# A change to a kernel

A Trainium2 kernel in raw Bass. Each change is traced through the code before it is run; then its result is given, and at the end why.

## The inputs

From the reference program:

~~~python
kernel_name = 'mk_gnn_resnorm_d4_gnn_r8_4a4dd9'
~~~

The reference program's inputs, by name, type and shape:

~~~text
x: float32 [6250, 128]
src: int32 [106250]
dst: int32 [106250]
edge_attr_64: float32 [106250, 64]
node_vec: float32 [6250]
L0_gnn_Wrel1: float32 [512, 128]
L0_gnn_brel1: float32 [512]
L0_gnn_Wroot1: float32 [512, 128]
L0_gnn_g1: float32 [512]
L0_gnn_b1: float32 [512]
L0_gnn_Wrel2: float32 [512, 512]
L0_gnn_brel2: float32 [512]
L0_gnn_Wroot2: float32 [512, 512]
L0_gnn_g2: float32 [512]
L0_gnn_b2: float32 [512]
L0_gnn_Wcls: float32 [128, 512]
L0_gnn_bcls: float32 [128]
L1_gnn_W1: float32 [128, 128]
L1_gnn_b1: float32 [128]
L1_gnn_W2: float32 [128, 128]
L3_gnn_Wl: float32 [128, 128]
L3_gnn_bl: float32 [128]
L3_gnn_Wr: float32 [128, 128]
L3_gnn_br: float32 [128]
L3_gnn_We: float32 [64, 128]
L3_gnn_att: float32 [4, 32]
L3_gnn_bias_out: float32 [128]
L3_gnn_gn_weight: float32 [128]
L3_gnn_gn_bias: float32 [128]
L3_gnn_gn_mean_scale: float32 [128]
~~~

## The kernel

This version passes the check below. Parts that the changes do not touch are left out, as marked.

~~~python
import concourse.bass as bass
from concourse import mybir
from contextlib import ExitStack
F32 = mybir.dt.float32
BF16 = mybir.dt.bfloat16
I32 = mybir.dt.int32
ALU = mybir.AluOpType
ACT = mybir.ActivationFunctionType
AX = mybir.AxisListType
N = 6250
E = 106250
F = 128
DH = 512
DE = 64
HEADS = 4
C = F // HEADS
FN = F + 1
FH = F + HEADS
P = 128
NT = -(-N // P)
NTP = NT + NT % 2
# ... lines 22 to 25 left out
U = 16
# ... lines 27 to 36 left out
BLK = TURNS3
HJ = HEADS * BLK
LEN = U3 * P
FX = F + 2 * HEADS + DE
# ... lines 41 to 45 left out
EPS = 1e-5
W = 2 * F + 1
def wait(eng, sem, value):
    if isinstance(value, int) and value <= 0:
        return
    eng.wait_ge(sem, value)
def turns(eng, body, n, last=0):
    body(0)
    with eng.Fori(1, n) as it:
        body(it)
class Memory:
    def __init__(self, nc, ctx):
        self.nc, self.ctx, self.sems = nc, ctx, []
# ... lines 59 to 63 left out
    def sb(self, name, shape, dt=F32):
        return self.ctx.enter_context(self.nc.sbuf_tensor(name, shape, dt))
    def bank(self, name):
        return self.ctx.enter_context(self.nc.psum_tensor(name, [P, 512], F32))
    def sem(self, name):
        self.sems.append(self.nc.alloc_semaphore(name))
        return self.sems[-1]
# ... lines 71 to 74 left out
def prepare(nc, g, a):
    with ExitStack() as ctx:
# ... lines 77 to 102 left out
        s_x = m.sem("s_x")
# ... lines 104 to 119 left out
        with nc.Block() as block:
            @block.gpsimd
            def _(p):
# ... lines 123 to 138 left out
                p.affine_select(out=g.ident[:, :], in_=g.ident[:, :], compare_op=ALU.not_equal, fill=1.0,
                                base=0, pattern=[[-1, P]], channel_multiplier=1).then_inc(s_init, 1)
# ... lines 141 to 216 left out
                def link(ins):
                    step(ins)
                    v.wait_ge(s_v, done)
# ... lines 220 to 263 left out
def max_pass(nc, g, tag, table, acc, clear=False):
    with ExitStack() as ctx:
# ... lines 266 to 285 left out
        s_go = m.sem(f"s_go{tag}")
# ... lines 287 to 304 left out
        with nc.Block() as block:
# ... lines 306 to 324 left out
                def body(it):
                    for h in range(2):
                        if not isinstance(it, int):
                            s.wait_ge(s_run, it * NG - NG + 2 * h + 2)
                        rows = g.d0flat[bass.ds(it * (U * P) + h * (U * P // 2), U * P // 2)]
                        s.dma_start(reset[:, h, :], rows.partition_broadcast(P)).then_inc(s_rst[h], 16)
                    if clear:
                        s.dma_start(g.M[bass.ds(it * P, P), 0:NT * P], zero[:, :]).then_inc(s_clear, 16)
# ... lines 333 to 384 left out
                def body(it):
                    for q in range(NG):
                        G = it * NG + q
                        for lag, stage in ((3, select), (1, transposed), (2, back)):
                            if not (isinstance(it, int) and q < lag):
                                stage(G - lag, (q - lag) % NG)
# ... lines 391 to 399 left out
            def _(v):
# ... lines 401 to 421 left out
                def add(G, q, k, T):
                    if k == 0:
                        wait(v, s_sel, G + 1)
                    wait(v, s_acc, G * GS + k)
                    to = acc[:, bass.ds(T[k] * P, P)]
                    v.tensor_tensor(to, to, sel[q % 2][:, k * P:(k + 1) * P], ALU.add).then_inc(s_acc, 1)
# ... lines 428 to 444 left out
                def step(it, q, last=0):
# ... lines 446 to 448 left out
                    at = lambda lag: (G - lag, (q - lag) % NG)
# ... lines 450 to 453 left out
                    if new:
# ... lines 455 to 457 left out
                        T = tiles_of(G, tregs)
# ... lines 459 to 470 left out
                    if new:
# ... lines 472 to 475 left out
                        v.tensor_tensor(nd[:, :], posd[:, :], poss, ALU.subtract).then_inc(s_c, 1)
# ... lines 477 to 488 left out
                    if new:
                        v.wait_ge(s_c, G * NCH + 3)
                        v.reciprocal(wn[:, :], dz[:, :]).then_inc(s_c, 1)
# ... lines 492 to 494 left out
                    if new:
                        v.wait_ge(s_c, G * NCH + 4)
                        v.scalar_tensor_tensor(out=w2[:, q % 2, :], in0=nd[:, :], scalar=0.0, in1=wn[:, :],
                                               op0=ALU.is_equal, op1=ALU.subtract).then_inc(s_c, 1)
                def body(it):
                    for q in range(NG):
                        step(it, q)
# ... lines 502 to 506 left out
        self.sem, self.names = sem, names
    def value(self, it, name, j):
        return it * (2 * len(self.names)) + 2 * self.names.index(name) + j + 1
    def wait(self, eng, it, name, j):
        eng.wait_ge(self.sem, self.value(it, name, j))
class Chain:
    def __init__(self, eng, sem, it, per):
        self.eng, self.sem, self.base, self.per, self.n = eng, sem, it * per, per, 0
    def link(self, ins):
        self.n += 1
        ins.then_inc(self.sem, 1)
        self.eng.wait_ge(self.sem, self.base + self.n)
    def end(self):
        assert self.n == self.per, (self.n, self.per)
def nodes_layernorm(v, ch, x, tmp, mean, var, s_root):
    ch.link(v.tensor_reduce(mean, x, AX.X, ALU.add))
    ch.link(v.tensor_scalar(mean, mean, 1.0 / F, None, ALU.mult))
    ch.link(v.tensor_tensor(x, x, bc_last(mean, F), ALU.subtract))
    ch.link(v.tensor_tensor(tmp, x, x, ALU.mult))
    ch.link(v.tensor_reduce(var, tmp, AX.X, ALU.add))
    ch.link(v.tensor_scalar(var, var, 1.0 / F, EPS, ALU.mult, ALU.add))
    ready = ch.n
    v.wait_ge(s_root, 1)
    ch.link(v.reciprocal(var, var))
    ch.link(v.tensor_tensor(x, x, bc_last(var, F), ALU.mult))
    return ready
def root_of_variance(block, ready, s, var, s_root):
    @block.scalar
    def _(e):
        e.wait_ge(s, ready)
        e.activation(var[:, :], var[:, :], ACT.Sqrt).then_inc(s_root, 1)
HALF_TILES = NTP // 2
HT = -(-ET // NTP)
def layer0(nc, g, a, tag, first, second):
    both = first and second
    with ExitStack() as ctx:
        m = Memory(nc, ctx)
        KD = DH // P
        sb = lambda name, shape: m.sb(name + tag, shape)
# ... lines 546 to 548 left out
        wcls = sb("wcls", [P, KD, F])
        w12 = sb("w12", [P, 2, F])
        vec = {n: sb(n, [P, DH]) for n in ("brel1", "g1", "b1", "brel2", "g2", "b2")}
        vec.update({n: sb(n, [P, F]) for n in ("bcls", "L1b1")})
        xs, xT = sb("xs", [P, 2, F]), sb("xT", [P, 2, P])
        low, finite = sb("low", [P, 2, P]), sb("finite", [P, 2, P])
        agg = sb("agg", [P, 2, P])
        h = [sb(f"h{i}", [P, 2, DH]) for i in range(2)]
        hT = [sb(f"hT{i}", [P, 2, DH]) for i in range(2)]
# ... lines 558 to 564 stand in the diff
        big = [m.bank(f"big{tag}{j}") for j in range(2)]
        small = [m.bank(f"small{tag}{j}") for j in range(2)]
        s_w = m.sem("s_w" + tag)
        s_load = [m.sem(f"s_load{tag}{j}") for j in range(2)]
        s_store = [m.sem(f"s_store{tag}{j}") for j in range(2)]
        s_chain = m.sem("s_chain" + tag)
        if both:
            keyb = g.posb[:, 0:2 * (HT + 2) * P].rearrange("p (i w) -> p i w", i=2)
            equal = g.posb[:, 2 * (HT + 2) * P:2 * (HT + 2) * P + 12 * P].rearrange("p (i w) -> p i w", i=4)
# ... lines 574 to 580 left out
        s_go = m.sem("s_go" + tag)
        pe_names, act_names, dve_names = [], [], []
        if first:
            pe_names += ["xT", "h1", "h1T"]
            act_names += ["xs", "xT", "root1", "h1T"] + ([] if both else ["hr"])
            dve_names += ["agg", "var1", "h1"]
        if second:
            pe_names += ["h2", "h2T", "cls", "yT", "x12"]
            act_names += ["root2", "h2T", "rooty", "yT", "x2"]
            dve_names += ([] if both else ["agg2"]) + ["var2", "h2", "vary", "y", "x12"]
        pe = Events(m.sem("s_pe" + tag), pe_names)
        act = Events(m.sem("s_act" + tag), act_names)
        dve = Events(m.sem("s_dve" + tag), dve_names)
        LINKS = 2 * ((2 + 6) * first + 2 * (second and not both) + (6 + 6 + 1) * second)
# ... lines 595 to 601 left out
        with nc.Block() as block:
            if both:
                @block.gpsimd
                def _(p):
                    def body(it):
                        for i in range(2):
                            p.wait_ge(s_cv, (it * 2 + i + 1) * 4)
                            p.sem_inc(s_go, 1)
                            for k in range(HT):
                                p.indirect_dma_start(out=g.M.rearrange("d s -> (d s)").unsqueeze(1),
                                                     out_offset=bass.IndirectOffsetOnAxis(ap=place[:, i, k:k + 1], axis=0),
                                                     in_=cnt[:, i, k:k + 1], in_offset=None).then_inc(s_put[i], 16)
                    turns(p, body, HALF_TILES)
            @block.sync
            def _(s):
                for to, of in loads:
                    s.dma_start(to, of).then_inc(s_w, 16)
                def body(it):
                    if both:
                        for i in range(2):
                            if not isinstance(it, int):
# ... lines 623 to 625 left out
                    for j in range(2):
                        T = it * 2 + j
                        if first and not both:
                            act.wait(s, it, "h1T", j)
                            s.dma_start(g.hT[bass.ds(T * P, P), :], hT[0][:, j, :]).then_inc(s_store[j], 16)
                            act.wait(s, it, "hr", j)
                            for q in range(KD):
                                s.dma_start(g.hq[q][bass.ds(T * P, P), 0:F], hr[:, j, q * F:(q + 1) * F]
                                            ).then_inc(s_store[j], 16)
                        if second:
                            if not both:
                                if not isinstance(it, int):
                                    pe.wait(s, it - 1, "h2", j)
                                s.dma_start(hT[0][:, j, :], g.hT[bass.ds(T * P, P), :]).then_inc(s_load[j], 16)
# ... lines 640 to 646 stand in the diff
                turns(s, body, HALF_TILES)
                if both:
# ... lines 649 to 656 stand in the diff
                    for j in range(2):
                        dve.wait(s, it, name, j)
                        s.activation(root[:, i, j:j + 1], mv[:, i, j, 1:2], ACT.Sqrt).then_inc(act.sem, 1)
                def body(it):
                    J = range(2)
                    if first:
                        for j in J:
                            s.activation(xs[:, j, :], g.xflat[:, bass.ds((it * 2 + j) * F, F)], ACT.Copy
                                         ).then_inc(act.sem, 1)
                        for j in J:
                            pe.wait(s, it, "xT", j)
                            s.activation(xT[:, j, :], tr[j][:, 0:P], ACT.Copy).then_inc(act.sem, 1)
                        roots(it, "var1", 0)
                        for j in J:
                            pe.wait(s, it, "h1T", j)
                            if not both and not isinstance(it, int):
                                s.wait_ge(s_store[j], it * (16 * (1 + KD)))
                            s.activation(hT[0][:, j, :], tr[j][:, :], ACT.Relu).then_inc(act.sem, 1)
                        if not both:
# ... lines 676 to 678 left out
                    if second:
                        roots(it, "var2", 1)
                        for j in J:
                            pe.wait(s, it, "h2T", j)
                            s.activation(hT[1][:, j, :], tr[j][:, :], ACT.Relu).then_inc(act.sem, 1)
                        roots(it, "vary", 2)
                        for j in J:
                            pe.wait(s, it, "yT", j)
# ... lines 687 to 695 stand in the diff
                t.wait_ge(s_w, 16 * len(loads))
                def body(it):
                    J = range(2)
                    later = not isinstance(it, int)
                    if first:
                        for j in J:
                            act.wait(t, it, "xs", j)
                            if later and not both:
# ... lines 704 to 716 left out
                    if second:
                        for j in J:
                            if both:
# ... lines 720 to 723 left out
                            for k in range(KD):
                                ins = t.matmul(big[j][:, :], hT[0][:, j, k * P:(k + 1) * P], wroot2[:, k, :],
                                               start=k == 0, stop=both and k == KD - 1)
                            if not both:
# ... lines 728 to 736 left out
                        for j in J:
                            act.wait(t, it, "h2T", j)
                            if later:
                                act.wait(t, it - 1, "x2", j)
# ... lines 741 to 753 left out
            def _(v):
                v.wait_ge(s_w, 16 * len(loads))
                def body(it):
# ... lines 757 to 759 left out
                    def count(n):
                        if not both:
                            return
                        for c in range(counted[0], counted[0] + n):
# ... lines 764 to 773 left out
                            if k == HT - 1:
# ... lines 775 to 777 left out
                                at = bass.ds((it * 2 + i) * HT, HT)
# ... lines 779 to 781 left out
                                v.tensor_tensor(move[:, :], move[:, :], g.other[:, at], ALU.bitwise_and).then_inc(s_cv, 1)
                                v.wait_ge(s_cv, (it * 2 + i) * 4 + 3)
                                v.tensor_tensor(place[:, i, :], g.place[:, at], move[:, :], ALU.bitwise_xor).then_inc(s_cv, 1)
                        counted[0] += n
                    def stats(j, i, x):
                        ch.link(v.bn_stats(st[:, i, j, :], x))
                        v.sem_inc(s_go, 1)
                        ch.link(v.bn_aggr(mv[:, i, j, :], st[:, i, j, :]))
                        v.tensor_scalar(mv[:, i, j, 1:2], mv[:, i, j, 1:2], EPS, None, ALU.add).then_inc(dve.sem, 1)
                    def norm(j, i, x, root_of):
                        act.wait(v, it, root_of, j)
                        ch.link(v.reciprocal(mv[:, i, j, 1:2], root[:, i, j:j + 1]))
                        ch.link(v.tensor_scalar(x, x, mv[:, i, j, 0:1], mv[:, i, j, 1:2], ALU.subtract, ALU.mult))
# ... lines 795 to 806 left out
                    if first:
                        for j in J:
                            part = g.accT[:, bass.ds((it * 2 + j) * P, P)]
# ... lines 810 to 812 left out
                            v.tensor_tensor(agg[:, j, :], finite[:, j, :], part, ALU.mult).then_inc(dve.sem, 1)
                        affine(0, "h1", ("brel1", "g1", "b1"), "root1")
                    if second:
# ... lines 816 to 837 left out
                        for j in J:
                            pe.wait(v, it, "x12", j)
                            to = g.yflat[:, bass.ds((it * 2 + j) * F, F)]
# ... lines 841 to 852 left out
            def _(v):
                v.memset(half[:, :, :], 0.5).then_inc(s_half, 1)
            @block.sync
            def _(s):
                s.wait_ge(s_half, 1)
                for q in range(DH // F):
                    s.dma_start(g.hq[q][:, F:2 * F].rearrange("(t p) f -> p t f", p=P), half[:, :, :]).then_inc(s_out, 16)
                    s.dma_start(g.hq[q][0:N, 2 * F:2 * F + 1], a["node_vec"].unsqueeze(1)).then_inc(s_out, 16)
                s.wait_ge(s_out, 32 * (DH // F))
# ... lines 862 to 866 left out
            def _(s):
                s.dma_start(g.agg2[q, :, :], g.accT).then_inc(s_k, 16)
                s.wait_ge(s_k, 16)
def all_have_equal(nc, g):
    CH = 512
# ... lines 872 to 897 left out
            def _(t):
                for c, (lo, n) in enumerate(chunks):
                    t.wait_ge(s_v, max(1, c))
                    t.matmul(shown[c % 2][:, 0:n], g.ones[:, :], high[:, lo:lo + n], start=True, stop=True
                             ).then_inc(s_t, 1)
def sum_pass(nc, g, tag, table, acc):
    with ExitStack() as ctx:
# ... lines 905 to 909 left out
        s_idx, s_go = m.sem(f"s_idx{tag}"), m.sem(f"s_go{tag}")
# ... lines 911 to 914 left out
        with nc.Block() as block:
# ... lines 916 to 947 left out
            def _(v):
# ... lines 949 to 955 left out
                def add(G, q):
                    v.load(regs, g.T[0:1, bass.ds(G * GS, GS)])
                    T = [v.snap(r, min_val=0, max_val=NT - 1) for r in regs]
                    wait(v, s_sel, G + 1)
                    for k in range(GS):
                        wait(v, s_acc, G * GS + k)
                        to = acc[:, bass.ds(T[k] * FN, FN)]
# ... lines 963 to 978 left out
def finish1(nc, g, tag):
    with ExitStack() as ctx:
        m = Memory(nc, ctx)
        mean, var = m.sb("mean1" + tag, [P, NTP]), m.sb("var1" + tag, [P, NTP])
        acc = g.acc[:, :].rearrange("p (t f) -> p t f", f=FN)
        s, s_root = m.sem("s_fin1" + tag), m.sem("s_root1" + tag)
# ... lines 985 to 987 left out
            def _(v):
                ch = Chain(v, s, 0, 0)
                ch.link(v.tensor_copy(g.deg[:, :], acc[:, :, F]))
                ch.link(v.tensor_tensor(g.y[:, :, :], g.y[:, :, :], bc_last(g.deg[:, :], F), ALU.mult))
                ch.link(v.tensor_tensor(g.xflat, g.xflat, g.yflat, ALU.add))
                ch.link(v.tensor_tensor(g.x[:, :, :], g.x[:, :, :], acc[:, :, 0:F], ALU.add))
                ready.append(nodes_layernorm(v, ch, g.x[:, :, :], g.y[:, :, :], mean[:, :], var[:, :], s_root))
            root_of_variance(block, ready[0], s, var, s_root)
CHAINS = 8
def scatter_pass(nc, g):
    HP = U * P // 2
    with ExitStack() as ctx:
# ... lines 1000 to 1008 left out
        before = m.sb("before2", [P, GS])
# ... lines 1010 to 1027 left out
        s_add = [m.sem(f"s_add2{i}") for i in range(CHAINS)]
        s_go = m.sem("s_go2")
        LK = 4
        with nc.Block() as block:
            @block.gpsimd
            def _(p):
# ... lines 1034 to 1036 left out
                p.affine_select(out=lower[:, :], in_=lower[:, :], compare_op=ALU.is_gt, fill=0.0,
                                base=0, pattern=[[-1, P]], channel_multiplier=1).then_inc(s_ini, 1)
# ... lines 1039 to 1058 left out
            def _(s):
# ... lines 1060 to 1062 left out
                def body(it):
                    for h in range(2):
                        if not isinstance(it, int):
                            s.wait_ge(s_same, it * NG - NG + 2 * h + 2)
                        at = bass.ds(it * (U * P) + h * HP, HP)
                        s.dma_start(dstb[:, h, :], g.drelflat[at].partition_broadcast(P)).then_inc(s_b[h], 16)
                        s.dma_start(srcb[:, h, :], g.srcflat[at].partition_broadcast(P)).then_inc(s_b[h], 16)
# ... lines 1070 to 1076 left out
                def body(it):
                    for q in range(NG):
                        G = it * NG + q
                        wait(s, s_v, G + 1)
                        wait(s, s_s, G - 1)
                        s.activation(val[:, q % 2, :], vps[q % 2][:, :], ACT.Copy).then_inc(s_vc, 1)
                        if not (isinstance(it, int) and q < 1):
                            sums(G - 1, (q - 1) % NG)
# ... lines 1085 to 1087 left out
            def _(t):
# ... lines 1089 to 1097 left out
                def body(it):
                    for q in range(NG):
                        G = it * NG + q
                        t.load(regs, g.T[0:1, bass.ds(G * GS, GS)])
                        T = [t.snap(r, min_val=0, max_val=NT - 1) for r in regs]
# ... lines 1103 to 1113 left out
            def _(v):
# ... lines 1115 to 1117 left out
                def body(it):
                    for q in range(NG):
# ... lines 1120 to 1141 left out
                        v.tensor_scalar(far[:, :], srcs, spare[:, :], -1.0, ALU.subtract, ALU.mult).then_inc(s_c, 1)
# ... lines 1143 to 1150 left out
def add_sums(nc, g):
    with ExitStack() as ctx:
        m = Memory(nc, ctx)
        part = [m.sb(f"part{i}", [P, NTP, F]) for i in range(2)]
        s, s_ld = m.sem("s_fin2g"), [m.sem(f"s_ld2{i}") for i in range(2)]
        with nc.Block() as block:
            @block.sync
            def _(y):
                for c in range(CHAINS):
                    wait(y, s, c - 1)
                    y.dma_start(part[c % 2][:, :, :], g.sums[c][0:NP, :].rearrange("(t p) f -> p t f", p=P)
                                ).then_inc(s_ld[c % 2], 16)
            @block.vector
            def _(v):
                ch = Chain(v, s, 0, 0)
                for c in range(CHAINS):
                    v.wait_ge(s_ld[c % 2], 16 * (c // 2 + 1))
                    ch.link(v.tensor_tensor(g.x[:, :, :], g.x[:, :, :], part[c % 2][:, :, :], ALU.add))
def dense_tables(nc, g, a):
    with ExitStack() as ctx:
# ... lines 1171 to 1182 left out
        first, after = m.sb("first_t", [P, KB]), m.sb("after_t", [P, KB])
# ... lines 1184 to 1188 left out
        s_ini, s_ld = m.sem("s_init_t"), m.sem("s_ldt")
# ... lines 1190 to 1192 left out
        with nc.Block() as block:
            @block.gpsimd
            def _(p):
# ... lines 1196 to 1200 left out
                p.iota(spare[:, :], [[P, KB * P]], base=0, channel_multiplier=1).then_inc(s_ini, 1)
                p.memset(g.earlier[:, :], EARLIER).then_inc(s_ini, 1)
                p.wait_ge(s_ini, 7)
                p.affine_select(out=g.earlier[:, :], in_=g.earlier[:, :], compare_op=ALU.is_gt, fill=1.0,
                                base=P, pattern=[[-1, 3 * P]], channel_multiplier=1).then_inc(s_ini, 1)
            @block.sync
            def _(s):
                s.wait_ge(s_ini, 4)
                for to, name in ((dst_i, "dst"), (src_i, "src")):
                    s.dma_start(to[:, 0:ET // P, :], a[name][0:full * P].rearrange("(b p e) -> p b e", p=P, e=P)).then_inc(s_ld, 16)
                    s.dma_start(to[0:EF - full, ET // P, :],
                                a[name][full * P:EF * P].rearrange("(p e) -> p e", e=P)).then_inc(s_ld, 16)
                    s.dma_start(to[EF - full:EF - full + 1, ET // P, 0:EREM], a[name][EF * P:E].unsqueeze(0)).then_inc(s_ld, 16)
                s.dma_start(next_i[:, 0:ET // P], a["dst"][P:(full + 1) * P].rearrange("(b p e) -> p b e", p=P, e=P)[:, :, 0]
                            ).then_inc(s_ld, 16)
                s.dma_start(next_i[0:EF - full - 1, ET // P:ET // P + 1],
                            a["dst"][(full + 1) * P:EF * P].rearrange("(p e) -> p e", e=P)[:, 0:1]).then_inc(s_ld, 16)
                s.dma_start(next_i[EF - full - 1:EF - full, ET // P:ET // P + 1],
                            a["dst"][EF * P:EF * P + 1].unsqueeze(0)).then_inc(s_ld, 16)
# ... lines 1220 to 1225 left out
            def _(t):
                t.wait_ge(s_v, 16)
                i = 0
                for b in range(KB):
                    for of in (key, src_f, dst_f):
                        wait(t, s_cp, i - 1)
                        t.transpose(tr[i % 2][:, 0:P], of[:, b, :], g.ident[:, :]).then_inc(s_tr, 1)
                        i += 1
                t.matmul(badp[:, 0:1], g.ones[:, :], bad[:, :], start=True, stop=True).then_inc(s_bad, 1)
            @block.vector
            def _(v):
                ch = Chain(v, s_v, 0, 0)
                v.wait_ge(s_ld, 16 * 9)
# ... lines 1239 to 1247 left out
                ch.link(v.tensor_scalar(pad[:, :, :], dst_f[:, :, :], float(N), None, ALU.is_ge))
                ch.link(v.scalar_tensor_tensor(out=key[:, :, :], in0=pad[:, :, :], scalar=float(1 << 23), in1=key[:, :, :],
                                               op0=ALU.mult, op1=ALU.add))
                ch.link(v.tensor_scalar(first[:, :], dst_f[:, :, 0], float(N), None, ALU.min))
                ch.link(v.tensor_tensor(whole[:, :], first[:, :], dst_f[:, :, P - 1], ALU.is_equal))
                ch.link(v.tensor_scalar(after[:, :], next_i[:, :], float(N), None, ALU.min))
                ch.link(v.tensor_tensor(wide[:, :], after[:, :], first[:, :], ALU.subtract))
# ... lines 1255 to 1258 left out
                assert ch.n == 16
                i = 0
                for b in range(KB):
                    for to in (g.keycol[:, b * P:(b + 1) * P], cols_i[:, 0, b * P:(b + 1) * P], cols_i[:, 1, b * P:(b + 1) * P]):
                        v.wait_ge(s_tr, i + 1)
                        v.tensor_copy(to, tr[i % 2][:, 0:P]).then_inc(s_cp, 1)
                        i += 1
                v.wait_ge(s_cp, i)
                ch.link(v.tensor_scalar(mask[:, :], cols_i[:, 1, :], NT * P, -1, ALU.is_ge, ALU.mult))
                ch.link(v.tensor_scalar(cols_i[:, 1, :], cols_i[:, 1, :], 13, None, ALU.arith_shift_left))
                ch.link(v.tensor_tensor(g.place[:, :], cols_i[:, 0, :], cols_i[:, 1, :], ALU.bitwise_or))
                ch.link(v.tensor_scalar(spare_row[:, :], spare_row[:, :], 13, None, ALU.arith_shift_left))
                ch.link(v.tensor_tensor(spare[:, :], spare[:, :], spare_row[:, :], ALU.bitwise_or))
                ch.link(v.tensor_tensor(g.other[:, :], g.place[:, :], spare[:, :], ALU.bitwise_xor))
                ch.link(v.tensor_tensor(mask[:, :], mask[:, :], g.other[:, :], ALU.bitwise_and))
                ch.link(v.tensor_tensor(g.place[:, :], g.place[:, :], mask[:, :], ALU.bitwise_xor))
# ... lines 1275 to 1280 stand in the diff
    PAIRS = CH // 2
    assert NT == WC * CH + 1 and CH == 2 * PAIRS
    with ExitStack() as ctx:
        m = Memory(nc, ctx)
        x3 = m.sb("x3d", [P, NT, 3, F], BF16)
        part = 7
        rest = m.sb("restd", [P, 2, part, F])
        mat = m.sb("matd", [P, 2, NT, WC * P], BF16)
        ps = [m.bank(f"psd{i}") for i in range(4)]
        s_x, s_ld, s_pe, s_add = m.sem("s_xd"), [m.sem(f"s_ldd{i}") for i in range(2)], m.sem("s_ped"), m.sem("s_addd")
        tmp = m.sb("tmpd", [P, 4, F])
        with nc.Block() as block:
            @block.sync
            def _(s):
                def load(c, b, w):
                    s.dma_start(mat[:, b, :, 0:w * P],
                                g.M[0:NT * P, bass.ds(c * (WC * P), w * P)].rearrange("(t p) s -> p t s", p=P)
                                ).then_inc(s_ld[b], 16)
                def body(it):
                    for b in range(2):
                        wait(s, s_pe, (it * 2 + b - 1) * WC)
                        load(it * 2 + b, b, WC)
                load(0, 0, WC)
                load(1, 1, WC)
                with s.Fori(1, PAIRS) as it:
                    for b in range(2):
                        s.wait_ge(s_pe, (it * 2 + b - 1) * WC)
                        load(it * 2 + b, b, WC)
                s.wait_ge(s_pe, (CH - 1) * WC)
                load(CH, 0, 1)
            @block.tensor
            def _(t):
                t.wait_ge(s_x, 4 * NT // part)
                def tile(S, b, k):
                    wait(t, s_add, S - 3)
                    for T in range(NT):
                        ins = t.matmul(ps[k][:, 0:3 * F], mat[:, b, T, k * P:(k + 1) * P],
                                       x3[:, T, :, :].rearrange("p i f -> p (i f)"), start=T == 0, stop=T == NT - 1)
                    ins.then_inc(s_pe, 1)
                def body(it):
                    for b in range(2):
                        t.wait_ge(s_ld[b], 16 * (it + 1))
                        for k in range(WC):
                            tile((it * 2 + b) * WC + k, b, k)
                turns(t, body, PAIRS)
                t.wait_ge(s_ld[0], 16 * (PAIRS + 1))
                tile(CH * WC, 0, 0)
            @block.vector
            def _(v):
                n = 0
                def link(ins):
                    nonlocal n
                    ins.then_inc(s_x, 1)
                    n += 1
                for c in range(NT // part):
                    at = slice(c * part, (c + 1) * part)
                    r = rest[:, c % 2, :, :]
                    link(v.tensor_copy(x3[:, at, 0, :], g.x[:, at, :]))
                    v.wait_ge(s_x, n)
                    link(v.tensor_tensor(r, g.x[:, at, :], x3[:, at, 0, :], ALU.subtract))
                    v.wait_ge(s_x, n)
                    link(v.tensor_copy(x3[:, at, 1, :], r))
                    v.wait_ge(s_x, n)
                    link(v.tensor_tensor(x3[:, at, 2, :], r, x3[:, at, 1, :], ALU.subtract))
                v.wait_ge(s_x, n)
                assert n == 4 * NT // part
                def add(S, k):
                    to = g.xflat[:, bass.ds(S * F, F)]
                    v.wait_ge(s_pe, S + 1)
                    v.tensor_tensor(tmp[:, k, :], to, ps[k][:, 0:F], ALU.add).then_inc(s_x, 1)
                    v.wait_ge(s_x, S * 2 + 4 * NT // part + 1)
                    v.tensor_tensor(tmp[:, k, :], tmp[:, k, :], ps[k][:, F:2 * F], ALU.add).then_inc(s_x, 1)
                    v.wait_ge(s_x, S * 2 + 4 * NT // part + 2)
                    v.tensor_tensor(to, tmp[:, k, :], ps[k][:, 2 * F:3 * F], ALU.add).then_inc(s_add, 1)
                def body(it):
                    for i in range(2 * WC):
                        add(it * (2 * WC) + i, i % WC)
                turns(v, body, PAIRS)
                add(CH * WC, 0)
def finish2(nc, g):
    with ExitStack() as ctx:
        m = Memory(nc, ctx)
        mean, var = m.sb("mean2", [P, NTP]), m.sb("var2", [P, NTP])
        tmp = m.sb("tmp2", [P, NTP, F])
        ready, s_root, s_fin = [], m.sem("s_root2"), m.sem("s_fin2")
        with nc.Block() as block:
            @block.vector
            def _(v):
                ch = Chain(v, s_fin, 0, 0)
                ready.append(nodes_layernorm(v, ch, g.x[:, :, :], tmp[:, :, :], mean[:, :], var[:, :], s_root))
            root_of_variance(block, ready[0], s_fin, var, s_root)
def layer3_nodes(nc, g, a):
    with ExitStack() as ctx:
# ... lines 1374 to 1378 left out
        xr, rest = m.sb("xr3w", [P, 2, F]), m.sb("rest3", [P, 2, F])
# ... lines 1380 to 1382 left out
        s_store = [m.sem(f"s_store3{j}") for j in range(2)]
        pe = Events(m.sem("s_pe3"), ["xT", "lr"])
        act = Events(m.sem("s_act3"), ["xs", "xT"])
        dve = Events(m.sem("s_dve3"), ["xl", "xr", "hi", "rest", "mid", "lo"])
        with nc.Block() as block:
            @block.sync
            def _(s):
# ... lines 1390 to 1392 left out
                def body(it):
                    for j in range(2):
                        dve.wait(s, it, "xl", j)
                        s.dma_start(g.xl_rows[bass.ds((it * 2 + j) * P, P), :], xl[:, j, :]).then_inc(s_store[j], 16)
                    for j in range(2):
                        dve.wait(s, it, "xr", j)
                        s.dma_start(g.xr_rows[bass.ds((it * 2 + j) * P, P), :], xr[:, j, :]).then_inc(s_store[j], 16)
                turns(s, body, HALF_TILES)
                for j in range(2):
                    s.wait_ge(s_store[j], 32 * HALF_TILES)
            @block.scalar
            def _(s):
                def body(it):
                    for j in range(2):
                        if not isinstance(it, int):
                            pe.wait(s, it - 1, "xT", j)
                        s.activation(xs[:, j, :], g.xflat[:, bass.ds((it * 2 + j) * F, F)], ACT.Copy).then_inc(act.sem, 1)
                    for j in range(2):
                        pe.wait(s, it, "xT", j)
                        s.activation(xT[:, j, :], tr[j][:, 0:P], ACT.Copy).then_inc(act.sem, 1)
                turns(s, body, HALF_TILES)
# ... lines 1414 to 1428 left out
            def _(v):
                v.wait_ge(s_w, 64)
                def part(it, j, i):
# ... lines 1432 to 1454 left out
def score_pass(nc, g, a):
    HP = 2 * GS * P
    with ExitStack() as ctx:
# ... lines 1458 to 1481 left out
        s_go = m.sem("s_go3")
# ... lines 1483 to 1485 left out
        with nc.Block() as block:
# ... lines 1487 to 1549 left out
            def _(t):
                regs = [t.alloc_register(f"v3{j}") for j in range(GS)]
                def body(it):
                    for q in range(NG3):
                        G, c, b = it * NG3 + q, q % NG, q % 2
                        t.load(regs, g.T[0:1, bass.ds(G * GS, GS)])
                        T = [t.snap(r, min_val=0, max_val=NT - 1) for r in regs]
# ... lines 1557 to 1568 left out
            def _(v):
# ... lines 1570 to 1574 left out
                def heads(it, q):
                    G = it * NG3 + q
                    wait(v, s_w, G + 1)
                    to = g.score[:, :].rearrange("p (c h j) -> p c h j", h=HEADS, j=BLK)[:, GS * q:GS * (q + 1), :, bass.ds(it, 1)]
# ... lines 1579 to 1606 left out
                def body(it):
                    for q in range(NG3):
                        step(it, q)
                turns(v, body, TURNS3)
                step(TURNS3, 0, False)
def segment_weights(nc, g):
    with ExitStack() as ctx:
# ... lines 1614 to 1616 left out
        S = m.sb("S6", [HJ, LEN])
# ... lines 1618 to 1627 left out
        small = m.bank("small6")
# ... lines 1629 to 1637 left out
        with nc.Block() as block:
            @block.vector
            def _(v):
# ... lines 1641 to 1680 left out
                for b in range(Q):
                    part = slice(b * 4 * P, (b + 1) * 4 * P)
# ... lines 1683 to 1691 left out
            def _(s):
                for h in range(HEADS):
                    s.dma_start(reset[h * BLK:(h + 1) * BLK, 0:LEN],
                                g.d0row[0:SPX, :].rearrange("(j c) e -> j (c e)", c=U3)).then_inc(s_rst, 16)
# ... lines 1696 to 1734 left out
def self_loops(nc, g, a):
    with ExitStack() as ctx:
# ... lines 1737 to 1745 left out
        s_c, s_x, s_e = m.sem("s_cl"), m.sem("s_xln"), m.sem("s_el")
        pe = Events(m.sem("s_pel"), ["lT", "z"])
        act = Events(m.sem("s_actl"), ["ls", "lT", "z"])
        LINKS = 13
        s_go = m.sem("s_gol")
        acc = g.out[:, :].rearrange("p (t f) -> p t f", f=FX)
        with nc.Block() as block:
            @block.sync
            def _(s):
                s.dma_start(xl[:, :, :], g.xl_rows.rearrange("(t p) f -> p t f", p=P)).then_inc(s_x, 16)
                s.dma_start(xr[:, :, :], g.xr_rows.rearrange("(t p) f -> p t f", p=P)).then_inc(s_x, 16)
# ... lines 1757 to 1786 left out
            def _(v):
                ch = Chain(v, s_c, 0, 0)
                deg = g.deg[:, :]
# ... lines 1790 to 1809 left out
def weighted_pass(nc, g, a):
    with ExitStack() as ctx:
# ... lines 1812 to 1827 left out
        with nc.Block() as block:
            @block.sync
            def _(s):
                def body(it):
                    for q in range(NG3):
                        G, c = it * NG3 + q, q % NG
                        wait(s, s_val, G - NG + 1)
                        s.dma_start(rows[:, c, :].rearrange("p (k f) -> p k f", k=GS),
                                    g.rows[bass.ds(G * GS, GS), :, :].rearrange("k e f -> e k f")).then_inc(s_r[c], 16)
                turns(s, body, TURNS3)
# ... lines 1838 to 1879 left out
            def _(v):
# ... lines 1881 to 1883 left out
                def add(G, q):
                    v.load(regs, g.T[0:1, bass.ds(G * GS, GS)])
                    T = [v.snap(r, min_val=0, max_val=NT - 1) for r in regs]
                    wait(v, s_o, G + 1)
                    for k in range(GS):
                        wait(v, s_out, G * GS + k)
                        to = g.out[:, bass.ds(T[k] * FX, FX)]
                        v.tensor_tensor(to, to, ops[q % 2][k // 2][:, (k % 2) * FX:(k % 2 + 1) * FX], ALU.add
                                        ).then_inc(s_out, 1)
                def body(it):
                    for q in range(NG3):
                        G, c = it * NG3 + q, q % NG
                        wait(v, s_o, G - NG + 1)
                        v.tensor_tensor(hot[:, c, :, :], bc_mid(g.iota_n[:, :], GS),
                                        bc_last(g.drel[:, bass.ds(G * GS, GS)], P), ALU.is_equal).then_inc(s_hot, 1)
                        if not (isinstance(it, int) and q < 2):
                            add(G - 2, (q - 2) % NG)
# ... lines 1901 to 1903 left out
def finish3(nc, g, a):
    with ExitStack() as ctx:
# ... lines 1906 to 1916 left out
        s, s_w, s_root, s_sum, s_groot = m.sem("s5"), m.sem("s_w5"), m.sem("s_root5"), m.sem("s_sum5"), m.sem("s_gr5")
        ready = []
        with nc.Block() as block:
            @block.sync
            def _(e):
                e.dma_start(xl[:, :, :], g.xl_rows.rearrange("(t p) f -> p t f", p=P)).then_inc(s_w, 16)
                for n in names:
                    e.dma_start(vec[n][:, :], a["L3_gnn_" + n].partition_broadcast(P)).then_inc(s_w, 16)
            @block.vector
            def _(v):
# ... lines 1927 to 1929 left out
                acc = g.out[:, :].rearrange("p (t f) -> p t f", f=FX)
# ... lines 1931 to 1965 left out
            def _(t):
                for i, (bank, rows) in enumerate(((mp, out[:, :]), (vp, sqf))):
                    t.wait_ge(s, ready[i])
                    for T in range(NT):
                        w = g.valid if T == NT - 1 else g.ones
                        ins = t.matmul(bank[:, 0:F], w[:, :], rows[:, T * F:(T + 1) * F], start=T == 0, stop=T == NT - 1)
                    ins.then_inc(s_sum, 1)
            @block.scalar
            def _(e):
                e.wait_ge(s, ready[2])
                e.activation(scale[:, :], scale[:, :], ACT.Sqrt).then_inc(s_groot, 1)
                e.wait_ge(s, ready[3])
                e.activation(var[:, :], var[:, :], ACT.Sqrt).then_inc(s_root, 1)
# ... lines 1979 to 1986 left out
            def _(s):
                s.dma_start(g.We[:, :], a["L3_gnn_We"][:, :]).then_inc(s_w, 16)
                s.dma_start(g.att[:, :], a["L3_gnn_att"].rearrange("h c -> (h c)").partition_broadcast(P)).then_inc(s_w, 16)
                s.wait_ge(s_w, 32)
# ... lines 1991 to 2007 left out
def build(nc, a, out):
# ... lines 2009 to 2021 left out
    g.x2 = dram("x2", (NP, F))
    g.sums = [dram(f"sums{c}", (NP + P, F)) for c in range(CHAINS)]
    g.M = dram("edge_counts", (TURNS * P, PITCH), BF16)
# ... lines 2025 to 2028 left out
    with ExitStack() as ctx:
        ctx.enter_context(nc.allow_non_contiguous_dma(reason="columns of positions and node tiles, a few thousand words"))
# ... lines 2031 to 2034 left out
        g.T = m.sb("T", [1, SPX], I32)
# ... lines 2036 to 2042 left out
        g.deg = m.sb("deg", [P, NTP])
        g.x = m.sb("x_nodes", [P, NTP, F])
        g.xflat = g.x[:, :, :].rearrange("p t f -> p (t f)")
        with ExitStack() as c12:
            m12 = Memory(nc, c12)
            g.acc = m12.sb("acc", [P, NTP * FN])
            g.accT = g.acc[:, 0:NP]
            g.y = m12.sb("y_nodes", [P, NTP, F])
            g.yflat = g.y[:, :, :].rearrange("p t f -> p (t f)")
            with ExitStack() as c0:
                m0 = Memory(nc, c0)
# ... lines 2054 to 2057 left out
                with ExitStack() as cp:
                    g.posb = Memory(nc, cp).sb("posb", [P, NP])
                    prepare(nc, g, a)
                    dense_tables(nc, g, a)
                    max_pass(nc, g, "a", g.xp[0:N, :], g.accT, True)
                    all_have_equal(nc, g)
                    lack = nc.values_load(g.lack[0:1, 0:1], min_val=0, max_val=N + 2 * KB * P)
                    with nc.If(lack > 0):
                        nc.all_engine_barrier()
                        layer0(nc, g, a, "f", True, False)
                        general_tables(nc, g, a)
                        for q in range(DH // F):
                            max_pass(nc, g, f"q{q}", g.hq[q][0:N, :], g.accT)
                            keep_agg2(nc, g, q)
                        layer0(nc, g, a, "s", False, True)
                        sum_pass(nc, g, "1g", g.x2[0:N, :], g.acc[:, :])
                        finish1(nc, g, "g")
                        scatter_pass(nc, g)
                        add_sums(nc, g)
# ... lines 2077 to 2084 stand in the diff
        store(nc, g, out)
def store(nc, g, out):
    with ExitStack() as ctx:
        s_o = Memory(nc, ctx).sem("s_stored")
        with nc.Block() as block:
            @block.sync
            def _(s):
                s.dma_start(out[0:(NT - 1) * P, :].rearrange("(t p) f -> p t f", p=P), g.x[:, 0:NT - 1, :]).then_inc(s_o, 16)
                s.dma_start(out[(NT - 1) * P:N, :], g.x[0:N - (NT - 1) * P, NT - 1, :]).then_inc(s_o, 16)
                s.wait_ge(s_o, 32)
def kernel(**inputs):
# ... lines 2096 to 2102 left out
    for name, v in inputs.items():
        v = np.asarray(v)
        if name in transposed:
            v, name = v.T, transposed[name]
# ... lines 2107 to 2117 left out
    out = nc.dram_tensor("out", (N, F), F32, kind="ExternalOutput").ap()
# ... lines 2119 to 2121 left out
~~~

## The check

Each version is built for the chip and then run in the instruction-level simulator with its race detector on. The run must end, and the outputs must be finite and agree with the reference within bounds. A version can fail by a data race, a semaphore race, a deadlock, NaN or inf, wrong values, a read of memory that it has not written, or a refusal by the build. The simulator fills memory that was never written with NaN and refuses most reads of bytes that still belong to an earlier tile. The race detector takes semaphore waits and drains, with what follows from them, as order. Queue order serves between TensorE's matmuls and transposes, except in the row-tile case below; on another engine it does not order a compute instruction's write after an earlier compute instruction's read, whatever the distance. It also counts as data races, when nothing orders them, two engines on one PSUM bank and 32-partition quadrant, reads included; two matmuls from different row tiles of one tiling mode into one bank and quadrant; and two Pool instructions in which different Q7 cores both read or both write the same 16 partitions, the cores being counted from each operand's start partition. A wait on an engine's compute instruction covers its earlier compute instructions. Most reads of SBUF or PSUM bytes last written under another tensor's name are refused, padding included.

## Change 1, to the kernel above

~~~diff
--- before.py
+++ after.py
@@ -558,7 +558,7 @@
         hr = sb("hr", [P, 2, DH])
         agg2, low2 = sb("agg2", [P, 2, DH]), sb("low2", [P, 2, DH])
         y, yT = sb("y", [P, 2, F]), sb("yT", [P, 2, P])
-        x2 = sb("x2", [P, 2, F])
+        x2 = None if both else sb("x2", [P, 2, F])
         st, mv = sb("st", [P, 3, 2, 6]), sb("mv", [P, 3, 2, 2])
         root = sb("root", [P, 3, 2])
         tr = [m.bank(f"tr{tag}{j}") for j in range(2)]
@@ -640,7 +640,7 @@
                                 s.dma_start(agg2[:, j, :].rearrange("p (q n) -> p q n", q=KD),
                                             g.agg2[:, :, bass.ds(T * P, P)].rearrange("q p n -> p q n")
                                             ).then_inc(s_load[j], 16)
-                    if second:
+                    if second and not both:
                         for j in range(2):
                             act.wait(s, it, "x2", j)
                             s.dma_start(g.x2[bass.ds((it * 2 + j) * P, P), :], x2[:, j, :]).then_inc(s_store[j], 16)
@@ -649,8 +649,9 @@
                     for i in range(2):
                         s.wait_ge(s_put[i], 16 * HT * HALF_TILES)
                 per = 16 * HALF_TILES * (1 if second else 1 + KD)
-                for j in range(2):
-                    s.wait_ge(s_store[j], per)
+                if not both:
+                    for j in range(2):
+                        s.wait_ge(s_store[j], per)
             @block.scalar
             def _(s):
                 def roots(it, name, i):
@@ -687,9 +688,13 @@
                             s.activation(yT[:, j, :], tr[j][:, 0:P], ACT.Copy).then_inc(act.sem, 1)
                         for j in J:
                             dve.wait(s, it, "x12", j)
-                            if not isinstance(it, int):
-                                s.wait_ge(s_store[j], it * 16)
-                            s.activation(x2[:, j, :], small[j][:, F:2 * F], ACT.Copy).then_inc(act.sem, 1)
+                            if both:
+                                to = g.accT[:, bass.ds((it * 2 + j) * P, P)]
+                            else:
+                                to = x2[:, j, :]
+                                if not isinstance(it, int):
+                                    s.wait_ge(s_store[j], it * 16)
+                            s.activation(to, small[j][:, F:2 * F], ACT.Copy).then_inc(act.sem, 1)
                 turns(s, body, HALF_TILES)
             @block.tensor
             def _(t):
@@ -1275,6 +1280,120 @@
                 ch.link(v.tensor_tensor(g.other[:, :], g.place[:, :], spare[:, :], ALU.bitwise_xor))
                 v.wait_ge(s_bad, 1)
                 v.tensor_copy(g.bad[:, :], badp[:, 0:1])
+def dense_sum(nc, g):
+    WC = 2
+    CH = NT // WC
+    PAIRS = CH // 2
+    assert NT == WC * CH + 1 and CH == 2 * PAIRS
+    BANKS = 2 * WC
+    with ExitStack() as ctx:
+        m = Memory(nc, ctx)
+        x2 = g.acc[:, 0:NT * F].rearrange("p (t f) -> p t f", f=F)
+        x3 = m.sb("x3s", [P, NT, 3 * F + 2], BF16)
+        part = 7
+        rest = m.sb("rests", [P, 2, part, F])
+        mat = m.sb("mats", [P, 2, NT, WC * P], BF16)
+        tmp = m.sb("tmps", [P, BANKS, F])
+        st, mv = m.sb("sts", [P, BANKS, 6]), m.sb("mvs", [P, BANKS, 2])
+        root = m.sb("roots", [P, BANKS])
+        ps = [m.bank(f"pss{i}") for i in range(BANKS)]
+        s_ld = [m.sem(f"s_lds{i}") for i in range(2)]
+        s_x, s_pe, s_add = m.sem("s_xs"), m.sem("s_pes"), m.sem("s_adds")
+        s_var, s_root, s_chain = m.sem("s_vars"), m.sem("s_roots"), m.sem("s_chains")
+        SPLIT = 4 * NT // part + 1
+        with nc.Block() as block:
+            @block.sync
+            def _(s):
+                for c in range(CH + 1):
+                    w = min(WC, NT - c * WC)
+                    wait(s, s_pe, (c - 1) * WC)
+                    s.dma_start(mat[:, c % 2, :, 0:w * P], g.M[c * WC * P:(c * WC + w) * P, 0:NT * P], transpose=True
+                                ).then_inc(s_ld[c % 2], 16)
+            @block.tensor
+            def _(t):
+                t.wait_ge(s_x, SPLIT)
+                def tile(S, b, k):
+                    wait(t, s_add, S - BANKS + 1)
+                    for T in range(NT):
+                        ins = t.matmul(ps[b * WC + k][:, 0:3 * F + 1], mat[:, b, T, k * P:(k + 1) * P],
+                                       x3[:, T, 0:3 * F + 1], start=T == 0, stop=T == NT - 1)
+                    ins.then_inc(s_pe, 1)
+                def body(it):
+                    for b in range(2):
+                        t.wait_ge(s_ld[b], 16 * (it + 1))
+                        for k in range(WC):
+                            tile((it * 2 + b) * WC + k, b, k)
+                turns(t, body, PAIRS)
+                t.wait_ge(s_ld[0], 16 * (PAIRS + 1))
+                tile(CH * WC, 0, 0)
+            @block.scalar
+            def _(e):
+                def one(S, i):
+                    e.wait_ge(s_var, S + 1)
+                    e.activation(root[:, i:i + 1], mv[:, i, 1:2], ACT.Sqrt).then_inc(s_root, 1)
+                def body(it):
+                    for i in range(BANKS):
+                        one(it * BANKS + i, i)
+                turns(e, body, PAIRS)
+                one(PAIRS * BANKS, 0)
+            @block.vector
+            def _(v):
+                n = 0
+                def link(ins):
+                    nonlocal n
+                    ins.then_inc(s_x, 1)
+                    n += 1
+                link(v.memset(x3[:, :, 3 * F:3 * F + 1], 1.0))
+                for c in range(NT // part):
+                    at = slice(c * part, (c + 1) * part)
+                    r = rest[:, c % 2, :, :]
+                    hi, mid, lo = (x3[:, at, i * F:(i + 1) * F] for i in range(3))
+                    link(v.tensor_copy(hi, x2[:, at, :]))
+                    v.wait_ge(s_x, n)
+                    link(v.tensor_tensor(r, x2[:, at, :], hi, ALU.subtract))
+                    v.wait_ge(s_x, n)
+                    link(v.tensor_copy(mid, r))
+                    v.wait_ge(s_x, n)
+                    link(v.tensor_tensor(lo, r, mid, ALU.subtract))
+                v.wait_ge(s_x, n)
+                assert n == SPLIT
+                LINKS = 8
+                def add(ch, S, i):
+                    to, of = g.xflat[:, bass.ds(S * F, F)], g.yflat[:, bass.ds(S * F, F)]
+                    v.wait_ge(s_pe, S + 1)
+                    v.tensor_copy(g.deg[:, bass.ds(S, 1)], ps[i][:, 3 * F:3 * F + 1]).then_inc(s_chain, 1)
+                    ch.n += 1
+                    ch.link(v.tensor_tensor(tmp[:, i, :], to, ps[i][:, 0:F], ALU.add))
+                    ch.link(v.tensor_tensor(tmp[:, i, :], tmp[:, i, :], ps[i][:, F:2 * F], ALU.add))
+                    v.tensor_tensor(tmp[:, i, :], tmp[:, i, :], ps[i][:, 2 * F:3 * F], ALU.add).then_inc(s_add, 1)
+                    v.wait_ge(s_add, S + 1)
+                    ch.link(v.scalar_tensor_tensor(out=to, in0=of, scalar=g.deg[:, bass.ds(S, 1)], in1=tmp[:, i, :],
+                                                   op0=ALU.mult, op1=ALU.add))
+                    ch.link(v.bn_stats(st[:, i, :], to))
+                    ch.link(v.bn_aggr(mv[:, i, :], st[:, i, :]))
+                    v.tensor_scalar(mv[:, i, 1:2], mv[:, i, 1:2], EPS, None, ALU.add).then_inc(s_var, 1)
+                def norm(ch, S, i):
+                    to = g.xflat[:, bass.ds(S * F, F)]
+                    v.wait_ge(s_root, S + 1)
+                    ch.link(v.reciprocal(mv[:, i, 1:2], root[:, i:i + 1]))
+                    ch.link(v.tensor_scalar(to, to, mv[:, i, 0:1], mv[:, i, 1:2], ALU.subtract, ALU.mult))
+                def body(it):
+                    ch = Chain(v, s_chain, it, BANKS * LINKS)
+                    if isinstance(it, int):
+                        ch.base, ch.n = -2, 2
+                    else:
+                        ch.base = it * (BANKS * LINKS) - 2
+                    for i in range(BANKS):
+                        S = it * BANKS + i
+                        if i or not isinstance(it, int):
+                            norm(ch, S - 1, (i - 1) % BANKS)
+                        add(ch, S, i)
+                turns(v, body, PAIRS)
+                ch = Chain(v, s_chain, 0, 0)
+                ch.base = PAIRS * BANKS * LINKS - 2
+                norm(ch, CH * WC - 1, BANKS - 1)
+                add(ch, CH * WC, 0)
+                norm(ch, CH * WC, 0)
 def dense_pass(nc, g):
     WC = 4
     CH = NT // WC
@@ -2077,8 +2196,9 @@
                     with nc.Else():
                         nc.all_engine_barrier()
                         layer0(nc, g, a, "b", True, True)
-                        sum_pass(nc, g, "1", g.x2[0:N, :], g.acc[:, :])
-                        finish1(nc, g, "")
+                        cp.close()
+                        c0.close()
+                        dense_sum(nc, g)
         dense_pass(nc, g)
         finish2(nc, g)
         layer3(nc, g, a)
~~~

### Trace

1. Hunks, in order.
   - `x2` in `layer0` becomes `None` when `both`.
   - The sync store of `x2` to `g.x2` is kept only for `second and not both`.
   - The final `s_store` waits are skipped when `both`.
   - The ACT copy of `small[j][:, F:2 * F]` goes to `g.accT` tile `it*2+j` when `both`, without the store wait.
   - New `dense_sum`: transposing loads of `g.M` into `mats`, 385-column matmuls into four banks, DVE adds and norm, writes to `g.deg` and `g.xflat`, semaphores `s_lds`, `s_xs`, `s_pes`, `s_adds`, `s_vars`, `s_roots`, `s_chains`.
   - In `build`, the Else branch closes `cp` and `c0` and calls `dense_sum` in place of `sum_pass` and `finish1`.

2. Does the ACT write into `g.accT` race with the DVE read `part = g.accT[...]`? For tile 0, DVE reads part in `agg`, later increments `x12`, and ACT does `dve.wait(s, it, "x12", j)` before its write. A wait covers earlier DVE instructions. Tile T is read only in its own trip, so trips 0, 12 and 24 behave alike. It closes on the `x12` wait.

3. Are any stores left without a wait? With `both`, the `h1T`/`hr` stores carry `first and not both`, and the `x2` store is now gated too, so `s_store` is never incremented and never waited on. PE still waits on `act` `"x2"`, which is still incremented once per j. The `s_put` waits stay, so the counts in `g.M` have landed.

4. Constants: NT = 49, NTP = 50, WC = 2, CH = 24, PAIRS = 12. The assert gives 49 = 2*24+1 and 24 = 2*12. `SPLIT` = 4*7+1 = 29, and the links are one memset plus 7*4, so 29.

5. Loads. Chunk c waits for `s_pe >= (c-1)*2`. Chunk 2 reuses slot 0 once `s_pe` is 2, when chunk 0's two tiles are done. Chunk 24 has w = 1, slot 0, and waits for 46, the end of chunk 22. PE waits `s_ld[b] >= 16*(it+1)`, and finally 208 on slot 0, which has received 13 loads. Two loads of one semaphore are never in flight together. The slots close.

6. Orientation and legality. `g.place` combines dst shifted by 13 with src, so `g.M` is [dst, src]. The sum over sources needs source on partitions and destination in columns, which a transpose of `g.M[c*256:..., 0:6272]` gives, with source index t*128+p. The dtype is 2-byte, the destination is SBUF, the issuer is SP, and partitions are a multiple of 16. The Trainium skill's DMA page allows these. The 3-D destination's handling by the builder is not printed. Only SP issues transposes in this block.

7. PSUM. 385 fp32 columns are 1540 bytes, within a 2048-byte bank. Bank `b*2+k` equals S mod 4, matching DVE's i. Tile 4 waits `s_add >= 1`; tile 48 waits 45, raised by S = 44, the previous user of bank 0. DVE's copy of column 384 into `g.deg` precedes its `s_add` increment, so it is covered. PE and DVE stay on different banks.

8. Does the chain count agree? One `add` gives six `s_chain` increments, one `norm` two. Trip 0 has 4*6+3*2 = 30; base -2 with n starting at 2 ends at wait 30. Trip 1 has base 30 and adds 32, to 62. After trip 11 the value is 30+11*32 = 382, and the tail base is 384-2 = 382. It closes.

9. The statistics. `mv` is read by ACT after `s_var >= S+1`, and DVE's reciprocal waits `s_root >= S+1`. `root` column i is overwritten for S+4 only after DVE has passed the link on its reciprocal. The third add into `tmp` raises `s_add` and is waited on before the `scalar_tensor_tensor`. All are ordered.

10. First-write check on operands. `x3` columns 0 to 384 are written; column 385 is never read. `x2` covers 49 tiles of `g.acc`, all written by ACT in `layer0`. `mats` is filled by each load over the columns used. Tile 49 of `g.x` keeps `layer0`'s value, not normalised again but written, since `layer0` runs 25 trips of two tiles.

11. What about `g.deg`? It is `m.sb("deg", [P, NTP])`, 50 columns. The removed `finish1` wrote `tensor_copy(g.deg[:, :], acc[:, :, F])`, all 50. The new writer is `g.deg[:, bass.ds(S, 1)]` with S from 0 to 11*4+3 = 47, then 48. Column 49 has no writer on the Else path. Does a reader touch it? `self_loops` takes `deg = g.deg[:, :]`, the whole width, beside `xl[:, :, :]` loaded from `xl_rows` as `(t p)`, which `layer3_nodes` stores in 2*25 = 50 tiles. The arithmetic on `deg` is in omitted lines, but the slice is full width. No printed line initialises `g.deg`, and with the old full copy none was needed. The column is therefore read while never written.

12. Space and closing. `dense_sum` takes 37828+7168+50176+2048 bytes plus small tiles, about 97.4 KB, beside `acc` and `y` (51.4 KB). That is about 1.6 KB above what `dense_pass` needs alone (147.2 KB) in its own phase, where `acc` and `y` are gone. `layer0` with `posb` and c0 still open does not bound it in printed bytes, and the total cannot be formed. `cp` closes before `c0`, in stack order, and the later exits find them empty.

13. Weighing. The semaphores, banks and copies close. The transposed destination's layout and dynamic scalar pointer rest on unprinted builder behaviour. The firmest fault is column 49 of `g.deg`, lost with `finish1` and read through `g.deg[:, :]` in `self_loops`, on every schedule. The forecast is a refusal over a read of never-written memory, with NaN as its other possible face.

Verdict before the run: it reads memory that it has not written, or goes out of bounds (chance of passing: 30 in 100).

### Result

The version was refused by the build.

~~~text
ValueError: Tensor name 'sts' already used (TensorDebugInfo(tensor_name='sts', format='NHCW', shape=VecI64([128, 3, 2, 6])))
  line 2239, in kernel: build(nc, aps, out)
  line 2201, in build: dense_sum(nc, g)
  line 1297, in dense_sum: st, mv = m.sb("sts", [P, BANKS, 6]), m.sb("mvs", [P, BANKS, 2])
  line 65, in sb: return self.ctx.enter_context(self.nc.sbuf_tensor(name, shape, dt))
~~~

## Trying a fix

The message says that the tensor name `sts` is taken, by a tensor of shape [128, 3, 2, 6]. `layer0`'s `sb` appends its tag to each name, and `build` calls it with tag "s" in the If branch, so `sb("st", [P, 3, 2, 6])` registers `sts` first. The added line `st, mv = m.sb("sts", ...)` in `dense_sum` asks for it again. Leaving a context does not free the name. The same tag makes `mvs`, `roots`, `s_pes` and `s_chains`, all repeated in `dense_sum`. A repair needs a suffix that no `layer0` tag forms; renaming the new function's own objects leaves the older code alone. Step 11's separate finding, column 49 of `g.deg` without a printed writer on the Else path, is mended with a memset, since `finish1` used to write all 50 columns.

~~~diff
--- before.py
+++ after.py
@@ -1290,15 +1290,15 @@
         m = Memory(nc, ctx)
         x2 = g.acc[:, 0:NT * F].rearrange("p (t f) -> p t f", f=F)
-        x3 = m.sb("x3s", [P, NT, 3 * F + 2], BF16)
+        x3 = m.sb("x3_sum", [P, NT, 3 * F + 2], BF16)
         part = 7
-        rest = m.sb("rests", [P, 2, part, F])
-        mat = m.sb("mats", [P, 2, NT, WC * P], BF16)
-        tmp = m.sb("tmps", [P, BANKS, F])
-        st, mv = m.sb("sts", [P, BANKS, 6]), m.sb("mvs", [P, BANKS, 2])
-        root = m.sb("roots", [P, BANKS])
-        ps = [m.bank(f"pss{i}") for i in range(BANKS)]
-        s_ld = [m.sem(f"s_lds{i}") for i in range(2)]
-        s_x, s_pe, s_add = m.sem("s_xs"), m.sem("s_pes"), m.sem("s_adds")
-        s_var, s_root, s_chain = m.sem("s_vars"), m.sem("s_roots"), m.sem("s_chains")
+        rest = m.sb("rest_sum", [P, 2, part, F])
+        mat = m.sb("mat_sum", [P, 2, NT, WC * P], BF16)
+        tmp = m.sb("tmp_sum", [P, BANKS, F])
+        st, mv = m.sb("st_sum", [P, BANKS, 6]), m.sb("mv_sum", [P, BANKS, 2])
+        root = m.sb("root_sum", [P, BANKS])
+        ps = [m.bank(f"ps_sum{i}") for i in range(BANKS)]
+        s_ld = [m.sem(f"s_ld_sum{i}") for i in range(2)]
+        s_x, s_pe, s_add = m.sem("s_x_sum"), m.sem("s_pe_sum"), m.sem("s_add_sum")
+        s_var, s_root, s_chain = m.sem("s_var_sum"), m.sem("s_root_sum"), m.sem("s_chain_sum")
         SPLIT = 4 * NT // part + 1
         with nc.Block() as block:
@@ -1344,4 +1344,5 @@
                     ins.then_inc(s_x, 1)
                     n += 1
+                v.memset(g.deg[:, NT:NTP], 0.0)
                 link(v.memset(x3[:, :, 3 * F:3 * F + 1], 1.0))
                 for c in range(NT // part):
~~~

Every tensor, bank and semaphore of `dense_sum` now ends in `_sum`, a form that no printed tag produces, so the collision is gone for all five names. The memset of column 49 touches bytes that no `add` writes, raises no counter, and so leaves `SPLIT` at 29. The remaining risk is what the refusal hid: the builder's handling of the transposing load into a 3-D destination, the pointer scalar at a register-held column, and the space total. Chance of passing: 66 in 100.

The patched version passed the check.

The run confirms that the renamed version builds and passes; it was not run on a chip. The patch cures the name fault and gives up no part of the change. "Every tensor, bank and semaphore of `dense_sum` now ends in `_sum`" is false: `ps_sum{i}` and `s_ld_sum{i}` end in a digit. No run tested the semaphore renames or the memset of `g.deg` alone, so neither is proven needed.

## Why change 1 failed

The rule comes from the message: a tensor name given as here, through `nc.sbuf_tensor(name, shape, dt)`, may be given once in the whole build, and leaving an `ExitStack` does not free it. Python traces both the `nc.If` body and the `nc.Else` body into one program, so two branches that can never both run still share one set of names.

Before the change the Else branch called `layer0` with tag "b", `sum_pass` with "1" and `finish1` with an empty tag, each unlike the tag used in the other branch. `dense_sum` has no tag parameter and wrote its endings out by hand.

Whether semaphore names too have to be unique is not run.

On a chip. The build refuses this version, so no program exists and nothing reaches a chip.

The trace in hindsight. No step compared the new names with existing ones. Step 1 lists the semaphores of `dense_sum` by name, and step 12 adds up its tensors, both taking every name as free.

Steps 11 and 13 ranked column 49 of `g.deg` first, as certain on every schedule. The build stopped before any run, so that fault is not run. It was also overstated, since the arithmetic on `deg` in `self_loops` is left out. The gap looks real: `g.deg[:, bass.ds(S, 1)]` stops at column 48. The patched version closes it with `v.memset(g.deg[:, NT:NTP], 0.0)`, which raises no semaphore and leaves `SPLIT` at 29. The counts in steps 4, 8 and 12 recount correctly.

Step 13 left the transposed destination and the dynamic scalar pointer to builder behaviour that is not printed. The patched version keeps both and builds.

To carry over. When a change adds named tensors to a kernel whose helpers append a tag to names, expand every tag in every traced branch, the other arm of an `If` included, and compare the results with the new names.
